# A change to a kernel

A Trainium2 kernel in Tile for eight cores. Each change is traced through the code before it is run; then its result is given, and at the end why.

## The inputs

From the reference program:

~~~python
kernel_name = 'mk_xattn_ffn_d2_seqx_r2_778531'
~~~

The reference program's inputs, by name, type and shape, before any split over the cores:

~~~text
x: bfloat16 [8, 512, 512]
ctx_768: bfloat16 [8, 512, 384]
L0_xattn_Wv: bfloat16 [256, 512]
L0_xattn_bv: bfloat16 [256]
L0_xattn_Wt: bfloat16 [256, 384]
L0_xattn_bt: bfloat16 [256]
L0_ffn_w1: bfloat16 [2048, 512]
L0_ffn_conv_w: bfloat16 [2048, 1, 3]
L0_ffn_conv_b: bfloat16 [2048]
L0_ffn_w2: bfloat16 [512, 2048]
L1_xattn_w_q: bfloat16 [512, 512]
L1_xattn_b_q: bfloat16 [512]
L1_xattn_w_k: bfloat16 [384, 512]
L1_xattn_b_k: bfloat16 [512]
L1_xattn_w_v: bfloat16 [384, 512]
L1_xattn_b_v: bfloat16 [512]
L1_xattn_w_o: bfloat16 [512, 512]
L1_xattn_b_o: bfloat16 [512]
L1_ffn_W_r: bfloat16 [512, 512]
L1_ffn_W_k: bfloat16 [512, 512]
L1_ffn_W_v: bfloat16 [512, 512]
L1_ffn_mu_r: bfloat16 [512]
L1_ffn_mu_k: bfloat16 [512]
~~~

## The kernel

This version passes the check below.

~~~python
from contextlib import ExitStack
from concourse import mybir
from concourse.masks import make_identity
F32 = mybir.dt.float32
BF16 = mybir.dt.bfloat16
U16 = mybir.dt.uint16
FP16 = mybir.dt.float16
ALU = mybir.AluOpType
ACT = mybir.ActivationFunctionType
AX = mybir.AxisListType
P = 128
GROUPS = [list(range(8))]
MAGIC = 12582912.0
EIGHT = ("core_a", "core_b", "hbm")
def input_shard_spec():
    return {
        "x": (EIGHT, None, None),
        "ctx_768": (EIGHT, None, None),
        "L0_ffn_w1": (EIGHT, None),
        "L0_ffn_w2": (None, EIGHT),
        "L1_ffn_W_r": (EIGHT, None),
        "L1_ffn_W_k": (EIGHT, None),
        "L1_ffn_W_v": (EIGHT, None),
    }
def kernel(tc, ins, outs):
    nc = tc.nc
    V, S, G, T = nc.vector, nc.scalar, nc.gpsimd, nc.tensor
    out = outs[0]
    with (
        tc.sbuf_pool(name="const", bufs=1) as cp,
        tc.sbuf_pool(name="work", bufs=2) as wp,
        tc.psum_pool(name="ps", bufs=1) as pp,
        ExitStack() as stack,
    ):
        def c(name, shape, dt=BF16):
            return cp.tile(shape, dt, name=name, tag=name)
        def w(name, shape, dt=BF16, bufs=2):
            return wp.tile(shape, dt, name=name, tag=name, bufs=bufs)
        def ca(name, shape, tag, dt=BF16):
            return cp.tile(shape, dt, name=name, tag=tag)
        def f512(name="f512"):
            return wp.tile([P, 512], F32, name=name, tag="f512", bufs=6)
        def one(shape, dt=F32):
            return pp.tile(shape, dt, name="one", tag="one", bufs=8)
        def send(cc, k, dst, src):
            return cc.remote_dma_broadcast_einops(dst, src, remote_sem=cc.sems[k], repeat="R p f -> S p R f")
        x_sb = ca("x_sb", [P, 4, 512], "x_sb")
        xr_ = ins["x"][0].rearrange("(i p) d -> p i d", p=P)
        nc.sync.dma_start(out=x_sb[:, 0:2, :], in_=xr_[:, 0:2, :])
        ctx = c("ctx", [P, 4, 384])
        nc.scalar.dma_start(out=ctx[:], in_=ins["ctx_768"][0].rearrange("(i p) d -> p i d", p=P))
        nc.sync.dma_start(out=x_sb[:, 2:4, :], in_=xr_[:, 2:4, :])
        Wt = c("Wt", [P, 2, 384])
        nc.scalar.dma_start(out=Wt[:], in_=ins["L0_xattn_Wt"][:, :].rearrange("(a p) d -> p a d", p=P))
        Wv = ca("Wv", [P, 2, 512], "Wv")
        nc.sync.dma_start(out=Wv[:], in_=ins["L0_xattn_Wv"][:, :].rearrange("(a p) d -> p a d", p=P))
        pro = ca("pro", [P, 4, 1024], "pro")
        w1s = pro[:, 0].rearrange("p (a d) -> p a d", a=2)
        nc.scalar.dma_start(out=w1s, in_=ins["L0_ffn_w1"][:, :].rearrange("(a p) d -> p a d", p=P))
        w2s = pro[:, 1].rearrange("p (a d) -> p a d", a=4)
        nc.sync.dma_start(out=w2s, in_=ins["L0_ffn_w2"][:, :].rearrange("(a p) h -> p a h", p=P))
        vecs0 = c("vecs0", [4, P])
        nc.gpsimd.dma_start(out=vecs0[0:2, :], in_=ins["L0_xattn_bv"][:].rearrange("(a p) -> a p", p=P))
        nc.gpsimd.dma_start(out=vecs0[2:4, :], in_=ins["L0_xattn_bt"][:].rearrange("(a p) -> a p", p=P))
        wrk = c("wrk", [P, 512])
        nc.scalar.dma_start(out=wrk[0:64, :], in_=ins["L1_ffn_W_r"][:, :])
        nc.sync.dma_start(out=wrk[64:128, :], in_=ins["L1_ffn_W_k"][:, :])
        wvv = c("wvv", [64, 512])
        nc.sync.dma_start(out=wvv[:], in_=ins["L1_ffn_W_v"][:, :])
        cw = c("cw", [16, 384])
        nc.sync.dma_start(out=cw[:], in_=ins["L0_ffn_conv_w"][:, :, :].rearrange("(a p) o j -> a (p o j)", p=P))
        wk = c("wk", [P, 3, 512])
        nc.sync.dma_start(out=wk[:], in_=ins["L1_xattn_w_k"][:, :].rearrange("(a p) d -> p a d", p=P))
        NV = 36
        vo = {}
        vecs = c("vecs", [NV, P])
        r0 = 0
        for nm, n in (("L0_ffn_conv_b", 16), ("L1_xattn_b_k", 4), ("L1_xattn_b_q", 4),
                      ("L1_xattn_b_v", 4), ("L1_ffn_mu_r", 4), ("L1_ffn_mu_k", 4)):
            nc.sync.dma_start(out=vecs[r0:r0 + n, :], in_=ins[nm][:].rearrange("(a p) -> a p", p=P))
            vo[nm] = r0
            r0 += n
        wvx = c("wvx", [P, 3, 512])
        nc.sync.dma_start(out=wvx[:], in_=ins["L1_xattn_w_v"][:, :].rearrange("(a p) d -> p a d", p=P))
        wq = c("wq", [P, 4, 512])
        nc.sync.dma_start(out=wq[:], in_=ins["L1_xattn_w_q"][:, :].rearrange("(a p) d -> p a d", p=P))
        wo = c("wo", [P, 4, 512])
        nc.sync.dma_start(out=wo[:], in_=ins["L1_xattn_w_o"][:, :].rearrange("(a p) d -> p a d", p=P))
        bo = c("bo", [P, 512])
        nc.sync.dma_start(out=bo[:], in_=ins["L1_xattn_b_o"][:].unsqueeze(0).to_broadcast([P, 512]))
        ident = c("ident", [P, P])
        make_identity(nc, ident[:])
        onesf = c("onesf", [P, P], F32)
        V.memset(onesf[:], 1.0)
        ones = c("ones", [P, P])
        V.memset(ones[:], 1.0)
        nhalf = c("nhalf", [P, 4], F32)
        G.memset(nhalf[:], -0.5)
        x3T = c("x3T", [P, 4, 514])
        G.memset(x3T[:, :, 0:2], 0.0)
        hsb = [c(f"hs{k}", [P, 2, 514]) for k in range(2)]
        for k in range(2):
            G.memset(hsb[k][:, :, 0:1], 0.0)
            G.memset(hsb[k][:, :, 513:514], 0.0)
        def col(nm, i):
            return vcol[:, vo[nm] + i:vo[nm] + i + 1]
        w12T = cp.tile([P, 16, 1024], BF16, name="w12T", tag="w12T")
        w1T = w12T[:, 0:8, :]
        w2T = w12T[:, 8:16, :]
        wffT = c("wffT", [P, 8, 768])
        totg = c("totg", [16, 8, 2], F32)
        wcc = stack.enter_context(tc.collective(replica_groups=GROUPS, shared_outs=[totg[:], w1T, w2T, wffT[:]], sems=4))
        def ev(eng, dst, src):
            if eng is S:
                S.copy(out=dst, in_=src)
            else:
                V.tensor_copy(dst, src)
        def normed(srcs):
            n = len(srcs)
            mv = w("mv", [P, 2, 2], F32, 6)
            for k, s in enumerate(srcs):
                st = w("bnst", [P, 6], F32, 4)
                V.bn_stats(out=st[:], in_=s)
                V.bn_aggr(out=mv[:, k, :], in_=st[:])
            rstd = w("rstd", [P, 2, 2], F32, 6)
            G.tensor_scalar(out=rstd[:, 1, 0:n], in0=mv[:, 0:n, 1], scalar1=1e-5, scalar2=None, op0=ALU.add)
            G.tensor_tensor(out=rstd[:, 0, 0:n], in0=rstd[:, 1, 0:n], in1=nhalf[:, 0:n], op=ALU.pow)
            xns = []
            for k, s in enumerate(srcs):
                xn = w("xn", [P, 512], BF16, 4)
                V.tensor_scalar(out=xn[:], in0=s, scalar1=mv[:, k, 0:1], scalar2=rstd[:, 0, k:k + 1], op0=ALU.subtract, op1=ALU.mult)
                xns.append(xn)
            return xns
        def flip(dst, srcs, nk, eng):
            n = len(srcs)
            ps = one([P, nk, n, P], BF16)
            for i, s in enumerate(srcs):
                for kt in range(nk):
                    T.transpose(ps[:, kt, i, :], s[:, kt * P:(kt + 1) * P], ident[:])
            ev(eng, dst, ps[:].rearrange("p k n f -> p k (n f)"))
        ctxT = c("ctxT", [P, 3, 512])
        xT = ca("xT", [P, 4, 512], "xT")
        WtT = ca("WtT", [P, 3, 256], "WtT")
        WvT = ca("WvT", [P, 4, 256], "WvT")
        pabs = c("pabs", [P, 2], F32)
        xn01 = normed([x_sb[:, i, :] for i in (0, 1)])
        xn23 = normed([x_sb[:, i, :] for i in (2, 3)])
        for k in range(2):
            junk = w("ta", [P, 1024], BF16, 3)
            S.activation(junk[:], pro[:, k], ACT.Abs, accum_out=pabs[:, k:k + 1])
        flip(ctxT[:, :, 0:256], [ctx[:, i, :] for i in (0, 1)], 3, V)
        flip(xT[:, :, 0:256], xn01, 4, S)
        flip(ctxT[:, :, 256:512], [ctx[:, i, :] for i in (2, 3)], 3, V)
        vps = one([P, 4], BF16)
        T.transpose(vps[:], vecs0[:], ident[0:4, 0:4])
        bvt = c("bvt", [P, 4], F32)
        V.tensor_copy(bvt[:], vps[:])
        flip(WtT[:], [Wt[:, a, :] for a in range(2)], 3, V)
        flip(xT[:, :, 256:512], xn23, 4, S)
        flip(WvT[:], [Wv[:, a, :] for a in range(2)], 4, V)
        ps = one([P, 2])
        T.matmul(ps[0:16, :], lhsT=onesf[:, 0:16], rhs=pabs[:], start=True, stop=True)
        tot = c("tot", [16, 2], F32)
        V.tensor_copy(tot[:], ps[0:16, :])
        inc0 = send(wcc, 3, totg[:], tot[:])
        wcc.wait_inc(wcc.sems[3], inc0, acquire=[totg[:]])
        w1raw = pro[:, 2]
        w2raw = pro[:, 3]
        ps = one([P, 4, 2, P], BF16)
        for kt in range(4):
            for a in range(2):
                T.transpose(ps[:, kt, a, :], w1s[:, a, kt * P:(kt + 1) * P], ident[:])
        S.copy(out=w1raw, in_=ps[:].rearrange("p k a f -> p (k a f)"))
        def project(dst, b0, wT, src, nk):
            y2 = w("ta", [P, 2, 512], BF16, 3)
            for m in range(2):
                ps = one([P, 512])
                for kt in range(nk):
                    T.matmul(ps[:], lhsT=wT[:, kt, m * P:(m + 1) * P], rhs=src[:, kt, :], start=kt == 0, stop=kt == nk - 1)
                bias = bvt[:, b0 + m:b0 + m + 1]
                V.tensor_scalar(out=dst[:, m, :], in0=ps[:], scalar1=bias, scalar2=None, op0=ALU.add)
                S.activation(y2[:, m, :], ps[:], ACT.Square, bias=bias)
            return y2
        def inv_norm(nm, y2):
            ps = one([P, 4])
            for i in range(4):
                for m in range(2):
                    T.matmul(ps[:, i:i + 1], lhsT=y2[:, m, i * P:(i + 1) * P], rhs=ones[:, 0:1], start=m == 0, stop=m == 1)
            ss = c(nm + "s", [P, 4], F32)
            V.tensor_scalar(out=ss[:], in0=ps[:], scalar1=1e-30, scalar2=None, op0=ALU.max)
            r = c(nm + "r", [P, 4], F32)
            G.tensor_tensor(out=r[:], in0=ss[:], in1=nhalf[:], op=ALU.pow)
            return ss, r
        tT = c("tT", [P, 2, 512])
        vT = c("vT", [P, 2, 512])
        t2 = project(tT, 2, WtT, ctxT, 3)
        v2 = project(vT, 0, WvT, xT, 4)
        ts_, rt = inv_norm("t", t2)
        vs_, rv = inv_norm("v", v2)
        rtp = one([P, 512])
        for i in range(4):
            dg = w("dgf", [P, P], F32, 4)
            V.tensor_scalar(out=dg[:], in0=ident[:], scalar1=rt[:, i:i + 1], scalar2=None, op0=ALU.mult)
            T.matmul(rtp[:, i * P:(i + 1) * P], lhsT=onesf[:], rhs=dg[:], start=True, stop=True)
        rts_ = ca("rts", [P, 512], "Wv", F32)
        S.copy(out=rts_[:], in_=rtp[:])
        si = c("si", [P, 4], F32)
        V.scalar_tensor_tensor(out=si[:], in0=vs_[:], scalar=1e8, in1=rv[:], op0=ALU.mult, op1=ALU.mult)
        tsum = c("tsum", [1, 2], F32)
        V.tensor_reduce(out=tsum[:], in_=totg[0:1].rearrange("p r f -> p f r"), axis=AX.X, op=ALU.add)
        ps = one([P, 2])
        T.matmul(ps[:], lhsT=onesf[0:1, :], rhs=tsum[:], start=True, stop=True)
        th = c("th", [P, 2], F32)
        V.tensor_scalar(out=th[:], in0=ps[:], scalar1=0.5 / (2048 * 512), scalar2=0.5e-5, op0=ALU.mult, op1=ALU.max)
        nth = c("nth", [P, 2], F32)
        V.tensor_scalar(out=nth[:], in0=th[:], scalar1=-1.0, scalar2=None, op0=ALU.mult)
        mean = c("mean", [P, 2], F32)
        V.tensor_scalar(out=mean[:], in0=th[:], scalar1=2.0, scalar2=None, op0=ALU.mult)
        def ternary(k, flat):
            ta = w("ta", [P, 1024], BF16, 3)
            tb = w("ta", [P, 1024], BF16, 3)
            V.tensor_scalar(out=ta[:], in0=flat, scalar1=th[:, k:k + 1], scalar2=None, op0=ALU.is_gt)
            V.tensor_scalar(out=tb[:], in0=flat, scalar1=nth[:, k:k + 1], scalar2=None, op0=ALU.is_lt)
            t = pro[:, k]
            V.tensor_tensor(out=t, in0=ta[:], in1=tb[:], op=ALU.subtract)
            return t
        inc1 = send(wcc, 0, w1T, ternary(0, w1raw))
        x1 = c("x1", [P, 4, 512], F32)
        xqT = ca("xqT", [P, 4, 512], "xqT")
        sm = c("sm", [P, 4, 8], F32)
        psds = []
        for i in range(4):
            ps = one([P, 512])
            for m in range(2):
                T.matmul(ps[:], lhsT=vT[:, m, i * P:(i + 1) * P], rhs=tT[:, m, :], start=m == 0, stop=m == 1)
            psds.append(ps)
        ds = []
        for i in range(4):
            A = f512()
            V.scalar_tensor_tensor(out=A[:], in0=rts_[:], scalar=si[:, i:i + 1], in1=psds[i][:], op0=ALU.min, op1=ALU.mult)
            V.scalar_tensor_tensor(out=x1[:, i, :], in0=A[:], scalar=rv[:, i:i + 1], in1=x_sb[:, i, :], op0=ALU.mult, op1=ALU.add, accum_out=sm[:, i, 0:1])
            V.tensor_scalar(out=sm[:, i, 1:2], in0=sm[:, i, 0:1], scalar1=-1.0 / 512, scalar2=None, op0=ALU.mult)
            d = f512()
            ds.append(d)
            S.activation(d[:], x1[:, i, :], ACT.Identity, bias=sm[:, i, 1:2])
            jk = w("jk", [P, 512])
            S.activation(jk[:], d[:], ACT.Square, accum_out=sm[:, i, 2:3])
            if i % 2 == 1:
                pr = slice(i - 1, i + 1)
                G.tensor_scalar(out=sm[:, pr, 3], in0=sm[:, pr, 2], scalar1=1.0 / 512, scalar2=1e-5, op0=ALU.mult, op1=ALU.add)
                G.tensor_tensor(out=sm[:, pr, 3], in0=sm[:, pr, 3], in1=nhalf[:, 0:2], op=ALU.pow)
        for pr in range(2):
            tl = (pr * 2, pr * 2 + 1)
            lo, hi = tl[0], tl[1] + 1
            for i in tl:
                V.tensor_reduce(out=sm[:, i, 4:5], in_=ds[i][:], axis=AX.X, op=ALU.max, apply_absolute_value=True)
            r_ = sm[:, lo:hi, 3]
            V.tensor_tensor(out=sm[:, lo:hi, 5], in0=sm[:, lo:hi, 4], in1=r_, op=ALU.mult)
            V.tensor_scalar(out=sm[:, lo:hi, 5], in0=sm[:, lo:hi, 5], scalar1=1e-5, scalar2=1.0 / 127.0, op0=ALU.max, op1=ALU.mult)
            V.reciprocal(out=sm[:, lo:hi, 6], in_=sm[:, lo:hi, 5])
            V.tensor_tensor(out=sm[:, lo:hi, 7], in0=sm[:, lo:hi, 6], in1=r_, op=ALU.mult)
            xqs = []
            for i in tl:
                d = ds[i]
                V.tensor_scalar(out=d[:], in0=d[:], scalar1=sm[:, i, 7:8], scalar2=MAGIC, op0=ALU.mult, op1=ALU.add)
                xq = w("xn", [P, 512], BF16, 4)
                V.tensor_scalar(out=xq[:], in0=d[:], scalar1=MAGIC, scalar2=sm[:, i, 5:6], op0=ALU.subtract, op1=ALU.mult)
                xqs.append(xq)
            flip(xqT[:, :, lo * P:hi * P], xqs, 4, S)
        ps = one([P, 2, 4, P], BF16)
        for hh in range(2):
            for a in range(4):
                T.transpose(ps[:, hh, a, :], w2s[:, a, hh * P:(hh + 1) * P], ident[:])
        S.copy(out=w2raw, in_=ps[:].rearrange("p k a f -> p (k a f)"))
        ps = one([P, NV], BF16)
        T.transpose(ps[:], vecs[:], ident[0:NV, 0:NV])
        vcol = c("vcol", [P, NV], F32)
        V.tensor_copy(vcol[:], ps[:])
        ps = one([P, 3, 16], BF16)
        for j in range(3):
            T.transpose(ps[:, j, :], cw[:].rearrange("a (p j) -> a p j", j=3)[:, :, j], ident[0:16, 0:16])
        cwc = c("cwc", [P, 16, 3])
        V.tensor_copy(cwc[:], ps[:].rearrange("p j m -> p m j"))
        kT = c("kT", [P, 4, 512])
        vat = c("vat", [P, 4, 512])
        for m in range(4):
            ps = one([P, 512])
            for kt in range(3):
                T.matmul(ps[:], lhsT=wk[:, kt, m * P:(m + 1) * P], rhs=ctxT[:, kt, :], start=kt == 0, stop=kt == 2)
            S.activation(kT[:, m, :], ps[:], ACT.Identity, bias=col("L1_xattn_b_k", m))
        for i in range(4):
            ps = one([P, 512])
            for kt in range(3):
                T.matmul(ps[:], lhsT=ctxT[:, kt, i * P:(i + 1) * P], rhs=wvx[:, kt, :], start=kt == 0, stop=kt == 2)
            S.copy(out=vat[:, i, :], in_=ps[:])
        inc2 = send(wcc, 1, w2T, ternary(1, w2raw))
        cws = c("cws", [P, 16, 3], F32)
        V.tensor_scalar(out=cws[:], in0=cwc[:], scalar1=mean[:, 0:1], scalar2=None, op0=ALU.mult)
        PEC = (0, 3, 6, 7)
        diag = c("diag", [P, 2 * len(PEC), 3, P])
        for k, mp in enumerate(PEC):
            m = mp * 2
            G.tensor_tensor(out=diag[:, 2 * k:2 * k + 2], in0=ident[:].unsqueeze(1).unsqueeze(1).to_broadcast([P, 2, 3, P]),
                            in1=cwc[:, m:m + 2, :].unsqueeze(3).to_broadcast([P, 2, 3, P]), op=ALU.mult)
        wcc.wait_inc(wcc.sems[0], inc1, acquire=[w1T])
        hsil = ca("hsil", [P, 16, 512], "hsil")
        hmax = c("hmax", [P, 2, 512])
        def silu_max(mp, a, src, **kw):
            m = mp * 2 + a
            S.activation(hsil[:, m, :], src, ACT.Silu, **kw)
            single = mp >= 6
            if not single and a == 0:
                return
            lo = m if single else m - 1
            n = m + 1 - lo
            ab = hmax if mp == 0 else w("ta", [P, 2, 512], BF16, 3)
            V.tensor_scalar(out=ab[:, 0:n].bitcast(U16), in0=hsil[:, lo:m + 1, :].bitcast(U16), scalar1=0x7FFF, scalar2=None, op0=ALU.bitwise_and)
            if mp > 0:
                V.tensor_tensor(out=hmax[:, 0:n], in0=hmax[:, 0:n], in1=ab[:, 0:n], op=ALU.max)
            if mp == 5:
                V.tensor_tensor(out=hmax[:, 0, :], in0=hmax[:, 0, :], in1=hmax[:, 1, :], op=ALU.max)
        for mp in range(8):
            ps = []
            for a in range(2):
                ps.append(one([P, 512]))
                for kt in range(4):
                    T.matmul(ps[a][:], lhsT=w1T[:, mp, kt * 256 + a * P:kt * 256 + (a + 1) * P], rhs=xqT[:, kt, :], start=kt == 0, stop=kt == 3)
            if mp in PEC:
                k = PEC.index(mp)
                hs = hsb[k % 2]
                for a in range(2):
                    S.activation(hs[:, a, 1:513], ps[a][:], ACT.Identity, scale=mean[:, 0:1])
                for a in range(2):
                    pc = one([P, 512])
                    for j in range(3):
                        T.matmul(pc[:], lhsT=diag[:, 2 * k + a, j, :], rhs=hs[:, a, j:j + 512], start=j == 0, stop=j == 2)
                    silu_max(mp, a, pc[:], bias=col("L0_ffn_conv_b", mp * 2 + a))
            else:
                ys = []
                for a in range(2):
                    m = mp * 2 + a
                    y = f512()
                    S.activation(y[:], ps[a][:], ACT.Identity, scale=cws[:, m, 1:2], bias=col("L0_ffn_conv_b", m))
                    V.scalar_tensor_tensor(out=y[:, 1:512], in0=ps[a][:, 0:511], scalar=cws[:, m, 0:1], in1=y[:, 1:512], op0=ALU.mult, op1=ALU.add)
                    V.scalar_tensor_tensor(out=y[:, 0:511], in0=ps[a][:, 1:512], scalar=cws[:, m, 2:3], in1=y[:, 0:511], op0=ALU.mult, op1=ALU.add)
                    ys.append(y)
                for a in range(2):
                    silu_max(mp, a, ys[a][:])
        wffr = c("wffr", [P, 4, 192])
        ps = one([P, 4, 256], BF16)
        for kt in range(4):
            T.transpose(ps[:, kt, 0:P], wrk[:, kt * P:(kt + 1) * P], ident[:])
            T.transpose(ps[:, kt, P:P + 64], wvv[:, kt * P:(kt + 1) * P], ident[0:64, 0:64])
        S.copy(out=wffr[:], in_=ps[:, :, 0:192])
        inc3 = send(wcc, 2, wffT[:], wffr[:].rearrange("p a d -> p (a d)"))
        wcc.wait_inc(wcc.sems[1], inc2, acquire=[w2T])
        wcc.wait_inc(wcc.sems[2], inc3, acquire=[wffT[:]])
        stack.close()
        wf = wffT[:].rearrange("p r (k q f) -> p r k q f", k=4, q=3)
        wkf = c("wkf", [P, 4, 512])
        for kt in range(4):
            G.tensor_copy(wkf[:, kt, :].rearrange("p (r f) -> p r f", r=8), wf[:, :, kt, 1, :])
        ps = one([P, 4, P], BF16)
        for i in range(4):
            T.transpose(ps[:, i, :], hmax[:, 0, i * P:(i + 1) * P], ident[:])
        hm = w("hm", [P, 4], F32)
        V.tensor_reduce(out=hm[:], in_=ps[:], axis=AX.X, op=ALU.max)
        V.tensor_scalar(out=hm[:], in0=hm[:], scalar1=1e-5, scalar2=1.0 / 127.0, op0=ALU.max, op1=ALU.mult)
        hscb = w("hscb", [P, 4])
        with nc.allow_low_precision("scale row is applied in bf16 and inverted from the same value"):
            V.reciprocal(out=hscb[:], in_=hm[:])
        ps = one([P, 512])
        for i in range(4):
            dg = w("dg", [P, P], BF16, 4)
            V.tensor_scalar(out=dg[:], in0=ident[:], scalar1=hscb[:, i:i + 1], scalar2=None, op0=ALU.mult)
            T.matmul(ps[:, i * P:(i + 1) * P], lhsT=ones[:], rhs=dg[:], start=True, stop=True)
        hrow = c("hrow", [P, 512])
        S.copy(out=hrow[:], in_=ps[:])
        hinv = w("hinv", [P, 4], F32)
        V.reciprocal(out=hinv[:], in_=hscb[:])
        V.tensor_scalar(out=hinv[:], in0=hinv[:], scalar1=mean[:, 1:2], scalar2=None, op0=ALU.mult)
        hq = hsil
        for m in range(16):
            h16 = w("h16", [P, 512], FP16)
            V.tensor_tensor(out=h16[:], in0=hsil[:, m, :], in1=hrow[:], op=ALU.mult)
            V.tensor_scalar(out=hq[:, m, :], in0=h16[:], scalar1=MAGIC, scalar2=MAGIC, op0=ALU.add, op1=ALU.subtract)
        bvb = ca("bvb", [P, 6, P], "WtT")
        for g in range(4):
            G.tensor_copy(bvb[:, g, :], col("L1_xattn_b_v", g).to_broadcast([P, P]))
        ps = one([P, 512])
        for g in range(4):
            T.matmul(ps[:], lhsT=bvb[:, g, :], rhs=wo[:, g, :], start=g == 0, stop=g == 3)
        bof = ca("bof", [P, 512], "WvT", F32)
        V.tensor_tensor(out=bof[:], in0=ps[:], in1=bo[:], op=ALU.add)
        x2b = ca("x2b", [P, 4, 512], "pro", F32)
        x2T = ca("x2T", [P, 4, 512], "xT")
        qT = ca("qT", [P, 4, 512], "xqT")
        oT = ca("oT", [P, 4, 512], "x_sb")
        sc = 1.0 / float(32.0 ** 0.5)
        def down(ch):
            pd = [one([P, 512]) for _ in range(2)]
            def part(lo, hi):
                for m in range(lo, hi):
                    for ii in range(2):
                        i = ch * 2 + ii
                        T.matmul(pd[ii][:], lhsT=hq[:, m, i * P:(i + 1) * P], rhs=w2T[:, m // 2, (m % 2) * 512:(m % 2 + 1) * 512], start=m == 0, stop=m == 15)
            return pd, part
        def stages_q(ch, pd):
            cs = slice(ch * 256, ch * 256 + 256)
            tl = (ch * 2, ch * 2 + 1)
            st = {}
            def s0():
                for ii, i in enumerate(tl):
                    V.scalar_tensor_tensor(out=x1[:, i, :], in0=pd[ii][:], scalar=hinv[:, i:i + 1], in1=x1[:, i, :], op0=ALU.mult, op1=ALU.add)
                st["xn"] = normed([x1[:, i, :] for i in tl])
            def s1():
                flip(x2T[:, :, cs], st["xn"], 4, V)
                for i in tl:
                    G.tensor_tensor(out=x2b[:, i, :], in0=x1[:, i, :], in1=bof[:], op=ALU.add)
            def s2(mm):
                ps = one([P, 2, 256])
                for a in range(2):
                    for kt in range(4):
                        T.matmul(ps[:, a, :], lhsT=wq[:, kt, (mm * 2 + a) * P:(mm * 2 + a + 1) * P], rhs=x2T[:, kt, cs], start=kt == 0, stop=kt == 3)
                for a in range(2):
                    V.tensor_scalar(out=qT[:, mm * 2 + a, cs], in0=ps[:, a, :], scalar1=col("L1_xattn_b_q", mm * 2 + a), scalar2=None, op0=ALU.add)
            return [s0, s1, lambda: s2(0), lambda: s2(1)]
        def attention(t0, n, fill):
            cs = slice(t0, t0 + n)
            nb = 512 // n
            sets = [(g, kp) for g in range(4) for kp in range(4 // nb)]
            def scores(s):
                g, kp = sets[s]
                pss = [one([P, nb, n]) for _ in range(4)]
                for b in range(nb):
                    kt = kp * nb + b
                    for j in range(4):
                        T.matmul(pss[j][:, b, :], lhsT=kT[j * 32:(j + 1) * 32, g, kt * P:(kt + 1) * P], rhs=qT[j * 32:(j + 1) * 32, g, cs], start=True, stop=True)
                return pss
            nxt = scores(0)
            for s, (g, kp) in enumerate(sets):
                if kp == 0:
                    po = one([P, 2, 256])
                    last = {}
                    pts = {}
                for j in range(4):
                    pt = w("pt", [P, nb, n], BF16, 14)
                    S.activation(pt[:], nxt[j][:], ACT.Exp, scale=sc)
                    for b in range(nb):
                        pts[kp * nb + b, j] = pt[:, b, :]
                if s + 1 < len(sets):
                    nxt = scores(s + 1)
                for b in range(nb):
                    kt = kp * nb + b
                    for j in range(4):
                        hd = (g * 4 + j) * 32
                        last[j] = T.matmul(po[j * 32:(j + 1) * 32, 0, 0:n], lhsT=vat[:, kt, hd:hd + 32], rhs=pts[kt, j], start=kt == 0, stop=kt == 3)
                if kp == 4 // nb - 1:
                    for kt in range(4):
                        for j in range(4):
                            mm = T.matmul(po[j * 32:(j + 1) * 32, 1, 0:n], lhsT=ones[:, 0:32], rhs=pts[kt, j], start=kt == 0, stop=kt == 3)
                            if kt == 0:
                                tc.add_manual_dep(mm.ins, last[j].ins.name, mybir.DependencyInfo(mybir.DependencyClass.NoSync, mybir.DependencyReason.DATA), reason="one accumulation group at a time in a bank")
                    rs_ = w("rs", [P, 256], F32)
                    V.reciprocal(out=rs_[:, 0:n], in_=po[:, 1, 0:n])
                    V.tensor_tensor(out=oT[:, g, cs], in0=po[:, 0, 0:n], in1=rs_[:, 0:n], op=ALU.mult)
                if fill:
                    fill.pop(0)()
        x3 = x1
        late = ca("late", [P, 16, 512], "hsil")
        xrT, xkT, kact = (late[:, 4 * k:4 * k + 4, :] for k in range(3))
        fin = late[:, 12:16, :].rearrange("p i d -> p (i d)")
        allf = cp.tile([P, 16384], BF16, name="allf", tag="w12T")
        def stages_tail(t0, n, hot):
            cs = slice(t0, t0 + n)
            tl = range(t0 // P, (t0 + n) // P)
            cur, prev = x3T[:, :, 2 + t0:2 + t0 + n], x3T[:, :, 1 + t0:1 + t0 + n]
            st = {}
            def s0():
                pss = []
                for i in tl:
                    ps = one([P, 512])
                    for g in range(4):
                        T.matmul(ps[:], lhsT=oT[:, g, i * P:(i + 1) * P], rhs=wo[:, g, :], start=g == 0, stop=g == 3)
                    pss.append(ps)
                for i, ps in zip(tl, pss):
                    V.tensor_tensor(out=x3[:, i, :], in0=ps[:], in1=x2b[:, i, :], op=ALU.add)
                st["xn"] = normed([x3[:, i, :] for i in tl])
            def s1():
                flip(cur, st["xn"], 4, S if hot else V)
                dif = w("dif", [P, 4, 256], BF16, 2)[:, :, 0:n]
                V.tensor_tensor(out=dif, in0=cur, in1=prev, op=ALU.subtract)
                for kt in range(4):
                    V.scalar_tensor_tensor(out=xkT[:, kt, cs], in0=dif[:, kt, :], scalar=col("L1_ffn_mu_k", kt), in1=prev[:, kt, :], op0=ALU.mult, op1=ALU.add)
                if hot:
                    for kt in range(4):
                        V.scalar_tensor_tensor(out=xrT[:, kt, cs], in0=dif[:, kt, :], scalar=col("L1_ffn_mu_r", kt), in1=prev[:, kt, :], op0=ALU.mult, op1=ALU.add)
                else:
                    G.tensor_tensor(out=dif, in0=dif, in1=vcol[:, vo["L1_ffn_mu_r"]:vo["L1_ffn_mu_r"] + 4].unsqueeze(2).to_broadcast([P, 4, n]), op=ALU.mult)
                    G.tensor_tensor(out=xrT[:, :, cs], in0=dif, in1=prev, op=ALU.add)
            mb = 512 // n
            def s2():
                for mm in range(4 // mb):
                    ps = one([P, mb, n])
                    for a in range(mb):
                        for kt in range(4):
                            T.matmul(ps[:, a, :], lhsT=wkf[:, kt, (mm * mb + a) * P:(mm * mb + a + 1) * P], rhs=xkT[:, kt, cs], start=kt == 0, stop=kt == 3)
                    kr = w("kr", [P, mb, n])
                    if hot:
                        S.activation(kr[:], ps[:], ACT.Relu)
                    else:
                        V.tensor_scalar(out=kr[:], in0=ps[:], scalar1=0.0, scalar2=None, op0=ALU.max)
                    V.tensor_tensor(out=kact[:, mm * mb:(mm + 1) * mb, cs], in0=kr[:], in1=kr[:], op=ALU.mult)
            def s3():
                st["r"] = []
                for i in tl:
                    ps = one([P, 512])
                    for kt in range(4):
                        T.matmul(ps[:], lhsT=xrT[:, kt, i * P:(i + 1) * P], rhs=wf[:, :, kt, 0, :], start=kt == 0, stop=kt == 3)
                    rt_ = f512()
                    S.activation(rt_[:], ps[:], ACT.Tanh, scale=0.5)
                    st["r"].append(rt_)
            def s4():
                for i, rt_ in zip(tl, st["r"]):
                    ps = one([P, 512])
                    for kt in range(4):
                        T.matmul(ps[:], lhsT=kact[:, kt, i * P:(i + 1) * P], rhs=wf[:, :, kt, 2, :], start=kt == 0, stop=kt == 3)
                    V.scalar_tensor_tensor(out=rt_[:], in0=rt_[:], scalar=1.0, in1=ps[:], op0=ALU.add, op1=ALU.mult)
                    V.scalar_tensor_tensor(out=fin[:, i * 512:(i + 1) * 512], in0=rt_[:], scalar=0.5, in1=x3[:, i, :], op0=ALU.mult, op1=ALU.add)
            return [s0, s1, s2, s3, s4]
        chunks = ((0, 256), (256, 128), (384, 128))
        fcc = [None]
        incs = {}
        def slot(k):
            t0, n = chunks[k]
            return allf[:, t0 * 32:(t0 + n) * 32].rearrange("p (r f) -> p r f", r=8)
        def put(k):
            t0, n = chunks[k]
            if fcc[0] is None:
                fcc[0] = stack.enter_context(tc.collective(replica_groups=GROUPS, shared_outs=[slot(j) for j in range(len(chunks))], sems=len(chunks)))
            incs[k] = send(fcc[0], k, slot(k), fin[:, t0 * 4:(t0 + n) * 4])
        def get(k):
            t0, n = chunks[k]
            fcc[0].wait_inc(fcc[0].sems[k], incs[k], acquire=[slot(k)])
            for i in range(n // P):
                nc.sync.dma_start(out=out[:, t0 + i * P:t0 + (i + 1) * P, :].rearrange("r p d -> p r d"), in_=slot(k).rearrange("p r (i d) -> p r i d", d=512)[:, :, i, :])
        def nop():
            pass
        pd0, part0 = down(0)
        part0(0, 16)
        q0 = stages_q(0, pd0)
        q0[0]()
        pd1, part1 = down(1)
        part1(0, 9)
        for f in q0[1:]:
            f()
        q1 = stages_q(1, pd1)
        attention(*chunks[0], [lambda: part1(9, 13), lambda: (part1(13, 16), q1[0]()), nop, q1[1], q1[2], q1[3]])
        f0 = stages_tail(*chunks[0], False)
        f1 = stages_tail(*chunks[1], True)
        attention(*chunks[1], f0[0:1] + [nop] + f0[1:2])
        attention(*chunks[2], [*f0[2:3], lambda: (f1[0](), f0[3]()), lambda: (f1[1](), f0[4](), put(0)), f1[2]])
        get(0)
        f1[3]()
        f2 = stages_tail(*chunks[2], True)
        f2[0]()
        f1[4]()
        put(1)
        for f in f2[1:]:
            f()
        put(2)
        get(1)
        get(2)
        stack.close()
~~~

## The check

Each version is built for the chip and then run in the instruction-level simulator with its race detector on. The run must end, and the outputs must be finite and agree with the reference within bounds. A version can fail by a data race, a semaphore race, a deadlock, NaN or inf, wrong values, a read of memory that it has not written, or a refusal by the build. The simulator fills memory that was never written with NaN and refuses most reads of bytes that still belong to an earlier tile. Tile gives a tile its slot at its first write; tiles of one tag take their slots in the order in which the code first writes them, while other ready work may be reordered; a deadlock over slots is found when the kernel is built.

## Change 1, to the kernel above

~~~diff
--- before.py
+++ after.py
@@ -71,6 +71,8 @@
         nc.sync.dma_start(out=cw[:], in_=ins["L0_ffn_conv_w"][:, :, :].rearrange("(a p) o j -> a (p o j)", p=P))
         wk = c("wk", [P, 3, 512])
         nc.sync.dma_start(out=wk[:], in_=ins["L1_xattn_w_k"][:, :].rearrange("(a p) d -> p a d", p=P))
+        wvx = c("wvx", [P, 3, 512])
+        nc.sync.dma_start(out=wvx[:], in_=ins["L1_xattn_w_v"][:, :].rearrange("(a p) d -> p a d", p=P))
         NV = 36
         vo = {}
         vecs = c("vecs", [NV, P])
@@ -80,8 +82,6 @@
             nc.sync.dma_start(out=vecs[r0:r0 + n, :], in_=ins[nm][:].rearrange("(a p) -> a p", p=P))
             vo[nm] = r0
             r0 += n
-        wvx = c("wvx", [P, 3, 512])
-        nc.sync.dma_start(out=wvx[:], in_=ins["L1_xattn_w_v"][:, :].rearrange("(a p) d -> p a d", p=P))
         wq = c("wq", [P, 4, 512])
         nc.sync.dma_start(out=wq[:], in_=ins["L1_xattn_w_q"][:, :].rearrange("(a p) d -> p a d", p=P))
         wo = c("wo", [P, 4, 512])
@@ -94,11 +94,15 @@
         V.memset(onesf[:], 1.0)
         ones = c("ones", [P, P])
         V.memset(ones[:], 1.0)
+        pick = c("pick", [P, 4, 32])
+        G.memset(pick[:], 0.0)
+        for g in range(4):
+            G.memset(pick[:, g, g:g + 1], 1.0)
         nhalf = c("nhalf", [P, 4], F32)
         G.memset(nhalf[:], -0.5)
         x3T = c("x3T", [P, 4, 514])
         G.memset(x3T[:, :, 0:2], 0.0)
-        hsb = [c(f"hs{k}", [P, 2, 514]) for k in range(2)]
+        hsb = [ca(f"hs{k}", [P, 2, 514], f"hs{k}") for k in range(2)]
         for k in range(2):
             G.memset(hsb[k][:, :, 0:1], 0.0)
             G.memset(hsb[k][:, :, 513:514], 0.0)
@@ -234,6 +238,26 @@
             for m in range(2):
                 T.matmul(ps[:], lhsT=vT[:, m, i * P:(i + 1) * P], rhs=tT[:, m, :], start=m == 0, stop=m == 1)
             psds.append(ps)
+        ps = one([P, NV], BF16)
+        T.transpose(ps[:], vecs[:], ident[0:NV, 0:NV])
+        vcol = c("vcol", [P, NV], F32)
+        V.tensor_copy(vcol[:], ps[:])
+        ps = one([P, 3, 16], BF16)
+        for j in range(3):
+            T.transpose(ps[:, j, :], cw[:].rearrange("a (p j) -> a p j", j=3)[:, :, j], ident[0:16, 0:16])
+        cwc = c("cwc", [P, 16, 3])
+        V.tensor_copy(cwc[:], ps[:].rearrange("p j m -> p m j"))
+        kT = c("kT", [P, 4, 512])
+        vat = c("vat", [P, 4, 512])
+        def key_value(i):
+            ps = one([P, 512])
+            for kt in range(3):
+                T.matmul(ps[:], lhsT=wk[:, kt, i * P:(i + 1) * P], rhs=ctxT[:, kt, :], start=kt == 0, stop=kt == 2)
+            S.activation(kT[:, i, :], ps[:], ACT.Identity, bias=col("L1_xattn_b_k", i))
+            ps = one([P, 512])
+            for kt in range(3):
+                T.matmul(ps[:], lhsT=ctxT[:, kt, i * P:(i + 1) * P], rhs=wvx[:, kt, :], start=kt == 0, stop=kt == 2)
+            S.copy(out=vat[:, i, :], in_=ps[:])
         ds = []
         for i in range(4):
             A = f512()
@@ -245,6 +269,7 @@
             S.activation(d[:], x1[:, i, :], ACT.Identity, bias=sm[:, i, 1:2])
             jk = w("jk", [P, 512])
             S.activation(jk[:], d[:], ACT.Square, accum_out=sm[:, i, 2:3])
+            key_value(i)
             if i % 2 == 1:
                 pr = slice(i - 1, i + 1)
                 G.tensor_scalar(out=sm[:, pr, 3], in0=sm[:, pr, 2], scalar1=1.0 / 512, scalar2=1e-5, op0=ALU.mult, op1=ALU.add)
@@ -272,32 +297,11 @@
             for a in range(4):
                 T.transpose(ps[:, hh, a, :], w2s[:, a, hh * P:(hh + 1) * P], ident[:])
         S.copy(out=w2raw, in_=ps[:].rearrange("p k a f -> p (k a f)"))
-        ps = one([P, NV], BF16)
-        T.transpose(ps[:], vecs[:], ident[0:NV, 0:NV])
-        vcol = c("vcol", [P, NV], F32)
-        V.tensor_copy(vcol[:], ps[:])
-        ps = one([P, 3, 16], BF16)
-        for j in range(3):
-            T.transpose(ps[:, j, :], cw[:].rearrange("a (p j) -> a p j", j=3)[:, :, j], ident[0:16, 0:16])
-        cwc = c("cwc", [P, 16, 3])
-        V.tensor_copy(cwc[:], ps[:].rearrange("p j m -> p m j"))
-        kT = c("kT", [P, 4, 512])
-        vat = c("vat", [P, 4, 512])
-        for m in range(4):
-            ps = one([P, 512])
-            for kt in range(3):
-                T.matmul(ps[:], lhsT=wk[:, kt, m * P:(m + 1) * P], rhs=ctxT[:, kt, :], start=kt == 0, stop=kt == 2)
-            S.activation(kT[:, m, :], ps[:], ACT.Identity, bias=col("L1_xattn_b_k", m))
-        for i in range(4):
-            ps = one([P, 512])
-            for kt in range(3):
-                T.matmul(ps[:], lhsT=ctxT[:, kt, i * P:(i + 1) * P], rhs=wvx[:, kt, :], start=kt == 0, stop=kt == 2)
-            S.copy(out=vat[:, i, :], in_=ps[:])
         inc2 = send(wcc, 1, w2T, ternary(1, w2raw))
         cws = c("cws", [P, 16, 3], F32)
         V.tensor_scalar(out=cws[:], in0=cwc[:], scalar1=mean[:, 0:1], scalar2=None, op0=ALU.mult)
-        PEC = (0, 3, 6, 7)
-        diag = c("diag", [P, 2 * len(PEC), 3, P])
+        PEC = (0, 3, 5, 6, 7)
+        diag = ca("diag", [P, 2 * len(PEC), 3, P], "diag")
         for k, mp in enumerate(PEC):
             m = mp * 2
             G.tensor_tensor(out=diag[:, 2 * k:2 * k + 2], in0=ident[:].unsqueeze(1).unsqueeze(1).to_broadcast([P, 2, 3, P]),
@@ -351,7 +355,8 @@
         for kt in range(4):
             T.transpose(ps[:, kt, 0:P], wrk[:, kt * P:(kt + 1) * P], ident[:])
             T.transpose(ps[:, kt, P:P + 64], wvv[:, kt * P:(kt + 1) * P], ident[0:64, 0:64])
-        S.copy(out=wffr[:], in_=ps[:, :, 0:192])
+        S.copy(out=wffr[:, :, 0:P], in_=ps[:, :, 0:P])
+        S.activation(wffr[:, :, P:192], ps[:, :, P:192], ACT.Copy, scale=0.5)
         inc3 = send(wcc, 2, wffT[:], wffr[:].rearrange("p a d -> p (a d)"))
         wcc.wait_inc(wcc.sems[1], inc2, acquire=[w2T])
         wcc.wait_inc(wcc.sems[2], inc3, acquire=[wffT[:]])
@@ -405,7 +410,7 @@
                         i = ch * 2 + ii
                         T.matmul(pd[ii][:], lhsT=hq[:, m, i * P:(i + 1) * P], rhs=w2T[:, m // 2, (m % 2) * 512:(m % 2 + 1) * 512], start=m == 0, stop=m == 15)
             return pd, part
-        def stages_q(ch, pd):
+        def stages_q(ch, pd, ae):
             cs = slice(ch * 256, ch * 256 + 256)
             tl = (ch * 2, ch * 2 + 1)
             st = {}
@@ -414,7 +419,7 @@
                     V.scalar_tensor_tensor(out=x1[:, i, :], in0=pd[ii][:], scalar=hinv[:, i:i + 1], in1=x1[:, i, :], op0=ALU.mult, op1=ALU.add)
                 st["xn"] = normed([x1[:, i, :] for i in tl])
             def s1():
-                flip(x2T[:, :, cs], st["xn"], 4, V)
+                flip(x2T[:, :, cs], st["xn"], 4, ae)
                 for i in tl:
                     G.tensor_tensor(out=x2b[:, i, :], in0=x1[:, i, :], in1=bof[:], op=ALU.add)
             def s2(mm):
@@ -423,9 +428,14 @@
                     for kt in range(4):
                         T.matmul(ps[:, a, :], lhsT=wq[:, kt, (mm * 2 + a) * P:(mm * 2 + a + 1) * P], rhs=x2T[:, kt, cs], start=kt == 0, stop=kt == 3)
                 for a in range(2):
-                    V.tensor_scalar(out=qT[:, mm * 2 + a, cs], in0=ps[:, a, :], scalar1=col("L1_xattn_b_q", mm * 2 + a), scalar2=None, op0=ALU.add)
+                    if ae is S and a == 0:
+                        S.activation(qT[:, mm * 2 + a, cs], ps[:, a, :], ACT.Identity, bias=col("L1_xattn_b_q", mm * 2 + a))
+                    else:
+                        V.tensor_scalar(out=qT[:, mm * 2 + a, cs], in0=ps[:, a, :], scalar1=col("L1_xattn_b_q", mm * 2 + a), scalar2=None, op0=ALU.add)
             return [s0, s1, lambda: s2(0), lambda: s2(1)]
-        def attention(t0, n, fill):
+        difs = [ca(f"dif{k}", [P, 1028], f"hs{k}") for k in range(2)]
+        ous = ca("ous", [P, 30 * 64], "diag", F32)
+        def attention(t0, n, fill, pooled):
             cs = slice(t0, t0 + n)
             nb = 512 // n
             sets = [(g, kp) for g in range(4) for kp in range(4 // nb)]
@@ -437,6 +447,9 @@
                     for j in range(4):
                         T.matmul(pss[j][:, b, :], lhsT=kT[j * 32:(j + 1) * 32, g, kt * P:(kt + 1) * P], rhs=qT[j * 32:(j + 1) * 32, g, cs], start=True, stop=True)
                 return pss
+            if pooled:
+                psum = one([P, n])
+                oU = []
             nxt = scores(0)
             for s, (g, kp) in enumerate(sets):
                 if kp == 0:
@@ -455,7 +468,16 @@
                     for j in range(4):
                         hd = (g * 4 + j) * 32
                         last[j] = T.matmul(po[j * 32:(j + 1) * 32, 0, 0:n], lhsT=vat[:, kt, hd:hd + 32], rhs=pts[kt, j], start=kt == 0, stop=kt == 3)
-                if kp == 4 // nb - 1:
+                if pooled:
+                    for b in range(nb):
+                        kt = kp * nb + b
+                        for j in range(4):
+                            T.matmul(psum[j * 32:(j + 1) * 32, :], lhsT=pick[:, g, :], rhs=pts[kt, j], start=g == 0 and kt == 0, stop=g == 3 and kt == 3)
+                    if kp == 4 // nb - 1:
+                        u = ous[:, t0 * 4 + g * n:t0 * 4 + (g + 1) * n]
+                        S.copy(out=u, in_=po[:, 0, 0:n])
+                        oU.append(u)
+                elif kp == 4 // nb - 1:
                     for kt in range(4):
                         for j in range(4):
                             mm = T.matmul(po[j * 32:(j + 1) * 32, 1, 0:n], lhsT=ones[:, 0:32], rhs=pts[kt, j], start=kt == 0, stop=kt == 3)
@@ -466,6 +488,13 @@
                     V.tensor_tensor(out=oT[:, g, cs], in0=po[:, 0, 0:n], in1=rs_[:, 0:n], op=ALU.mult)
                 if fill:
                     fill.pop(0)()
+            if pooled:
+                rc = w("rs", [P, 256], F32)
+                V.reciprocal(out=rc[:, 0:n], in_=psum[:])
+                for g in range(4):
+                    rb = w("rb", [P, 256], F32)
+                    V.stream_shuffle(out=rb[:, 0:n], in_=rc[:, 0:n], mask=[g] * 32)
+                    V.tensor_tensor(out=oT[:, g, cs], in0=oU[g], in1=rb[:, 0:n], op=ALU.mult)
         x3 = x1
         late = ca("late", [P, 16, 512], "hsil")
         xrT, xkT, kact = (late[:, 4 * k:4 * k + 4, :] for k in range(3))
@@ -487,9 +516,9 @@
                     V.tensor_tensor(out=x3[:, i, :], in0=ps[:], in1=x2b[:, i, :], op=ALU.add)
                 st["xn"] = normed([x3[:, i, :] for i in tl])
             def s1():
-                flip(cur, st["xn"], 4, S if hot else V)
-                dif = w("dif", [P, 4, 256], BF16, 2)[:, :, 0:n]
-                V.tensor_tensor(out=dif, in0=cur, in1=prev, op=ALU.subtract)
+                flip(cur, st["xn"], 4, S)
+                dif = difs[0 if hot and t0 == 384 else 1 if hot else 0][:, 0:4 * n].rearrange("p (k f) -> p k f", k=4)
+                (V if hot else G).tensor_tensor(out=dif, in0=cur, in1=prev, op=ALU.subtract)
                 for kt in range(4):
                     V.scalar_tensor_tensor(out=xkT[:, kt, cs], in0=dif[:, kt, :], scalar=col("L1_ffn_mu_k", kt), in1=prev[:, kt, :], op0=ALU.mult, op1=ALU.add)
                 if hot:
@@ -510,7 +539,7 @@
                         S.activation(kr[:], ps[:], ACT.Relu)
                     else:
                         V.tensor_scalar(out=kr[:], in0=ps[:], scalar1=0.0, scalar2=None, op0=ALU.max)
-                    V.tensor_tensor(out=kact[:, mm * mb:(mm + 1) * mb, cs], in0=kr[:], in1=kr[:], op=ALU.mult)
+                    (V if hot else G).tensor_tensor(out=kact[:, mm * mb:(mm + 1) * mb, cs], in0=kr[:], in1=kr[:], op=ALU.mult)
             def s3():
                 st["r"] = []
                 for i in tl:
@@ -526,7 +555,7 @@
                     for kt in range(4):
                         T.matmul(ps[:], lhsT=kact[:, kt, i * P:(i + 1) * P], rhs=wf[:, :, kt, 2, :], start=kt == 0, stop=kt == 3)
                     V.scalar_tensor_tensor(out=rt_[:], in0=rt_[:], scalar=1.0, in1=ps[:], op0=ALU.add, op1=ALU.mult)
-                    V.scalar_tensor_tensor(out=fin[:, i * 512:(i + 1) * 512], in0=rt_[:], scalar=0.5, in1=x3[:, i, :], op0=ALU.mult, op1=ALU.add)
+                    (V if hot else G).tensor_tensor(out=fin[:, i * 512:(i + 1) * 512], in0=rt_[:], in1=x3[:, i, :], op=ALU.add)
             return [s0, s1, s2, s3, s4]
         chunks = ((0, 256), (256, 128), (384, 128))
         fcc = [None]
@@ -548,22 +577,23 @@
             pass
         pd0, part0 = down(0)
         part0(0, 16)
-        q0 = stages_q(0, pd0)
+        q0 = stages_q(0, pd0, S)
         q0[0]()
         pd1, part1 = down(1)
         part1(0, 9)
         for f in q0[1:]:
             f()
-        q1 = stages_q(1, pd1)
-        attention(*chunks[0], [lambda: part1(9, 13), lambda: (part1(13, 16), q1[0]()), nop, q1[1], q1[2], q1[3]])
+        q1 = stages_q(1, pd1, S)
+        attention(*chunks[0], [lambda: part1(9, 13), lambda: (part1(13, 16), q1[0]()), nop, q1[1], q1[2], q1[3]], True)
         f0 = stages_tail(*chunks[0], False)
         f1 = stages_tail(*chunks[1], True)
-        attention(*chunks[1], f0[0:1] + [nop] + f0[1:2])
-        attention(*chunks[2], [*f0[2:3], lambda: (f1[0](), f0[3]()), lambda: (f1[1](), f0[4](), put(0)), f1[2]])
+        f2 = stages_tail(*chunks[2], True)
+        attention(*chunks[1], f0[0:1] + [nop] + f0[1:2], True)
+        attention(*chunks[2], [*f0[2:4], lambda: (f0[4](), f1[0](), put(0)), f1[1]], False)
         get(0)
+        f1[2]()
+        f2[0]()
         f1[3]()
-        f2 = stages_tail(*chunks[2], True)
-        f2[0]()
         f1[4]()
         put(1)
         for f in f2[1:]:
~~~

### Trace

1. Hunks in order.
- The `wvx` load moves ahead of `vecs` on the sync queue.
- `pick` [P,4,32] is new; `hsb` keeps tags `hs0`/`hs1` through `ca`.
- The `vcol`, `cwc`, `kT`, `vat` work moves up. `key_value(i)` runs inside the x1 loop and takes two "one" banks per call.
- `PEC` has five entries; `diag` becomes [P,10,3,128].
- The third part of `wffr` is halved.
- `stages_q` takes `ae`; its flip and half of the q bias go to ScalarE.
- `difs` share tags hs0/hs1; `ous` shares tag `diag`.
- `attention` gains `pooled`: `psum`, `pick` matmuls, `S.copy` to `ous`, reciprocal, `stream_shuffle`, multiply.
- Tail: `dif`, `kr` squaring and `fin` go to GpSimd when not hot; the 0.5 is dropped from `fin`.
- Schedule of f0, f1, f2 changes.

2. Moved loads and key/value. Is each operand written before `key_value(0)`? `wk`, `wvx`, `vecs`, `cw` are loaded at the top, `ctxT` is filled by two flips, and `V.tensor_copy(vcol[:], ps[:])` precedes the loop in program order. `col` reads `vcol` only when called. `ident[0:NV, 0:NV]` is unchanged. Each source has a writer under the same name.

3. Banks around `key_value`. Four `psds` are held; the `vcol` and `cwc` transposes take two more (six), and `key_value(0)` two more (eight). Call 1 needs slots: the `vcol` and `cwc` banks are released by VectorE copies placed ahead of the first `A`, and psds[0] after A. `S.activation(kT...)` waits for its matmuls and for `vcol`. No PE matmul behind a blocked slot is needed to release the earlier ones, so no cycle forms.

4. `PEC = (0,3,5,6,7)`. Trips: mp=0 gives k=0, hs0, diag 0..1; mp=5 gives k=2, hs0, diag 4..5; mp=7 gives k=4, hs0, diag 8..9, the last of ten. Does the new mp=5 disturb the max? `silu_max` still receives mp=5 with a=1, runs the pair max, then folds hmax[:,1] into hmax[:,0]. Edges 0 and 513 of hs stay zero, since writes cover 1:513.

5. Shared tags. hs is 2·514 = 1028 bf16, and `difs` is [P,1028], same bytes. n=256 uses 0:1024. `difs[0]` serves chunk 0 and then chunk 384; `difs[1]` serves chunk 256. Their first writes are in `s1`, after the convolution's last read, and Tile orders the release. `diag` is 10·3·128·2 = 7680 bytes and `ous` 1920·4 = 7680. Indices: chunk 0 covers 0..1023, chunk 1 covers 1024..1535. In bounds. Space change: the old `dif` freed 4096, `diag` adds 1536, `rb` 2048, `pick` 256, so the total does not grow.

6. Halving. `wffr[:, :, P:192]` is the q=2 part, read only in `s4` as `wf[:, :, kt, 2, :]`. (tanh+1)·(0.5·kv)+x3 equals the former formula. The k and r parts are copied unscaled.

7. GpSimd operands. `cur`, `prev`, `dif`, `kr`, `rt_`, `x3`, `fin` are all SBUF; no PSUM operand reaches GpSimd. Cross-engine reuse of `dif` in place comes after the VectorE reads of it, tracked by Tile. ScalarE reading PSUM in the q stage, with a per-partition bias from `vcol`, is legal.

8. Banks in pooled attention. Chunk 0: n=256, nb=2, eight sets. pd1 holds two banks. scores(0) takes four, released by Exp; scores(1) takes four; then `po` and `psum`: 2+4+1+1 = 8, exactly full. Does set 1 block? Its Exps free four, and scores(2) takes those; `po` is finished by `S.copy`, and `part1(13,16)` then q1[0] frees pd1. At set 4, s2(0) needs one: psum 1 + po 1 + scores(5) 4 + 1 = 7. Chunk 1: psum 1 + scores 4 + f0[0]'s two = 7, plus a po under evacuation = 8. Chunk 2, without `psum`, is lower. No slot cycle.

9. The `psum` accumulation. For each j the output is quadrant j in its own bank. `start=g == 0 and kt == 0` is true once per quadrant, and the last matmul is g=3, kt=3. The Trainium skill's PSUM page says first_mm clears the bank only on the quadrants written, so j=1's start does not clear j=0. Other groups use other banks. The sums are kept.

10. Which rows hold what? `G.memset(pick[:], 0.0)` then `pick[:, g, g:g+1]` = 1 for g = 0..3. For g=0 only output column 0 of the 32 is the sum; g=3 only column 3. So partition 32j+g receives the denominator of head 4g+j. Columns 4..31 of all four picks are zero, hence partitions 32j+4..32j+31 of `psum` accumulate finite exponentials times 0.0: exactly 0.0 after sixteen matmuls.

11. What reads those rows? `V.reciprocal(out=rc[:, 0:n], in_=psum[:])` takes all 128 partitions. On 112 of them the input is 0.0, so the result is inf, on every schedule. The bits are written, so this is not an unwritten read. Does inf reach the outputs? `mask=[g] * 32` picks partition g of each quadrant, g<4, so `rb` is finite and `oT` is right. The inf stays in `rc`, an SBUF intermediate. No line bounds the denominator first, whereas `inv_norm` applies `ALU.max` with 1e-30 before its power. The printed check names NaN or inf as a failure, and whether it inspects intermediates as well as outputs is not shown in the printed lines.

12. Remaining schedule. f1[0] follows attention on chunk 1, which completes `oT` 256:384. f1[1] reads `prev` at column 257, written by f0[1]. f2[0] comes after attention on chunk 2. put(0) follows f0[4]; put(1) follows f1[4]; put(2) follows f2's last stage. Three `fcc` semaphores, one per chunk, are unchanged.

13. Weighing. Slots, tags, indices and arithmetic close. The one fact left open is certain on every schedule: 28 rows of each quadrant of `rc` become inf in the first pooled attention. The outputs would otherwise be correct, so the forecast turns on whether a non-finite intermediate is rejected. The forecast is a stop at that reciprocal for inf, with a pass as the alternative if only outputs are inspected.

Verdict before the run: it produces NaN or inf (chance of passing: 40 in 100).

### Result

The version produced NaN or inf.

~~~text
concourse.bass_interp.WorkerFailure: Worker process crashed during simulation: 1 (exit code 1), 2 (exit code 1), 3 (exit code 1), 4 (exit code 1), 5 (exit code 1), 6 (exit code 1), 7 (exit code 1), 8 (exit code 1)
Worker 1 raised bass_rust.NonfiniteError: rs_1328 has 28672 nonfinite elements, 87.5%
(The other workers' errors are in this exception's `raised`, and on stderr.)
~~~

## Trying a fix

Steps 10 and 11 found it: the 28672 elements of `rs_1328` are 112 zero rows times n=256, inverted, 87.5% of the tile. Rows 4..31 of each quadrant need a positive sum; filling them in `pick` for g=0 serves both pooled calls and adds no work per chunk.

~~~diff
--- before.py
+++ after.py
@@ -99,4 +99,5 @@
         for g in range(4):
             G.memset(pick[:, g, g:g + 1], 1.0)
+        G.memset(pick[:, 0, 4:32], 1.0)
         nhalf = c("nhalf", [P, 4], F32)
         G.memset(nhalf[:], -0.5)
~~~

Rows 4..31 of each quadrant now sum head j's exponentials in group 0, so all 128 rows of `psum` are positive and `rc` is finite. Rows 0..3 keep their denominators, and `mask=[g] * 32` picks only those. No tile, bank or space is added. The shuffle, the reused `difs` and the reordered tail leave some risk of a second fault. A pass is expected. Chance of passing: 85 in 100.

The patched version passed the check.

The run confirms that with ones in columns 4..31 of `pick[:, 0, :]` the kernel passes, shuffle and reordered tail included; the patched version was not run on a chip. The inverted zeros are gone at their source, so the stop is gone. By the code the outputs are the same with or without the patch, because the shuffle never selects the filled rows: the patch satisfies the simulator's check and mends no wrong output. It adds one memset at setup and gives up no overlap and no part of the change. The chunk-1 call reads the same `pick`, so no other place needs mending.

## Why change 1 failed

The rule comes from the message: the simulator can stop on a non-finite value in an intermediate tile, not only in an output. An inversion over a whole tile that is then read whole, as the shuffle here reads `rc`, therefore needs a nonzero value in every row, used or not. Before the change `lhsT=ones[:, 0:32]` gave all 32 rows of a quadrant the same denominator, so `po[:, 1, 0:n]` held no zero row.

The bad rows are never used: `mask=[g] * 32` takes rows 0..3 only. By the code the outputs do not depend on them; it is the check that objects to the tile.

The trace in hindsight. The forecast was right, and steps 10 and 11 decided it; both hold.

Step 11 left open whether intermediates are inspected; the message settles that they are. Step 13 rested on that doubt. The patched version keeps the slot layout, accumulation flags and tail schedule of the change, and it passes, which supports steps 3 to 9 and 12 in the simulator.

To carry over. When a change packs sums through a sparse selector matrix and then inverts the whole tile, work out what the unselected rows hold. A zero there makes a non-finite intermediate that this check rejects when a later shuffle reads the whole tile, even if it never selects that row.
